# A change to a kernel

A Trainium2 kernel in raw Bass. Each change is traced through the code before it is run; then its result is given, and at the end why.

## The inputs

From the reference program:

~~~python
kernel_name = 'mk_metaformer_d2_conv_nhwc512_r4_d81c88'
~~~

The reference program's inputs, by name, type and shape:

~~~text
x: float32 [4, 32, 32, 128]
L0_conv_qkv_w: float32 [384, 128]
L0_conv_qkv_b: float32 [384]
L0_conv_proj_w: float32 [128, 128]
L0_conv_proj_b: float32 [128]
L0_ffn_router_w: float32 [128, 8]
L0_ffn_w1: float32 [8, 128, 256]
L0_ffn_w2: float32 [8, 256, 128]
L0_ffn_w3: float32 [8, 128, 256]
L1_conv_gamma: float32 [1, 1, 1, 128]
L1_conv_beta: float32 [1, 1, 1, 128]
L1_ffn_router_w: float32 [128, 8]
L1_ffn_router_b: float32 [8]
L1_ffn_w1: float32 [8, 128, 256]
L1_ffn_b1: float32 [8, 256]
L1_ffn_wg: float32 [8, 256, 256]
L1_ffn_bg: float32 [8, 256]
L1_ffn_wv: float32 [8, 256, 256]
L1_ffn_bv: float32 [8, 256]
L1_ffn_w2: float32 [8, 256, 128]
L1_ffn_b2: float32 [8, 128]
~~~

## The kernel

This version passes the check below. Parts that the changes do not touch are left out, as marked.

~~~python
import numpy as np
import concourse.bass as bass
from concourse import mybir
from contextlib import ExitStack
F32 = mybir.dt.float32
F32R = mybir.dt.float32r
BF16 = mybir.dt.bfloat16
I32, U32, U16 = mybir.dt.int32, mybir.dt.uint32, mybir.dt.uint16
ALU = mybir.AluOpType
ACT = mybir.ActivationFunctionType
AXIS_X = mybir.AxisListType.X
P = 128
TOKENS = 4 * 32 * 32
TILES = TOKENS // P
BLOCK = 512
BLOCKS = TOKENS // BLOCK
BT = BLOCK // P
WIN = 64
BW = BLOCK // WIN
HEADS, HD = 16, 8
HP = HEADS // 2
E, FF = 8, 256
FT = FF // P
UNITS = E * FT
GROUPS, MEMBERS = 4, 32
ATT_EPS, TOK_EPS, WHITEN_EPS = 1e-6, 1e-5, 1e-7
NEWTON_STEPS = 3
def constants():
    ch = np.arange(P)
    d = ch % HD
    head = ch // HD
    half = HD // 2
    inv = 1.0 / 10000.0 ** (2 * ((d % half) // 2) / half)
    n = np.arange(WIN)
    place = np.where(d[:, None] < half, n[None, :] // 8, n[None, :] % 8)
    ang = place * inv[:, None]
    cos, sin = np.cos(ang), np.sin(ang) * np.where(d % 2, 1.0, -1.0)[:, None]
    scale = HD ** -0.5
    e = np.arange(E)
    return {
        "ident": np.eye(P),
        "rope": np.concatenate([cos * scale, sin * scale, cos, sin], 1),
        "in_quad": (head[:, None] % 4 == np.arange(4)[None, :]),
        "block_mean": np.full((P, P), 1.0 / BLOCK),
        "same_group": (ch[:, None] // MEMBERS == ch[None, :] // MEMBERS),
        "minus_half": np.full((P, BT), -0.5),
        "first_wins": np.broadcast_to(E - e[None, :], (P, E)),
        "region": np.broadcast_to(REGION * e[None, :], (P, E)),
        "region_end": REGION * e[None, :] + ch[:, None],
        "up_to": np.broadcast_to((e[None, :] <= e[:, None]).reshape(1, E * E), (P, E * E)),
        "slot_no": np.broadcast_to(np.repeat(np.arange(GROUP_MAX), E + 1)[None, :], (P, GROUP_MAX * (E + 1))),
    }
def half_constants():
    one = np.uint16(0x3F80)
    return np.concatenate([np.eye(P), np.triu(np.ones((P, P)), 1), np.ones((P, P))], 1).astype(np.uint16) * one
REGION = TOKENS + P
REGION_ROWS = E * REGION + P
PAIRS = 2 * TOKENS
ROW, GATE_AT, PLACE_AT = 130, 128, 129
OUT_OF_RANGE = 1 << 20
FILL = 16
FILLS = -(-REGION_ROWS // (P * FILL))
UNIT = 8
MOE_GROUPS = (8, 16, 16, 31)
GROUP_AT = tuple(sum(MOE_GROUPS[:g]) for g in range(len(MOE_GROUPS)))
GROUP_MAX = max(MOE_GROUPS)
TILES_MOE = sum(MOE_GROUPS)
REGS = 8
RING = 16
YRING = 4
FLIGHTS = 8
CONST_AT, CONST_WIDTH = {}, 0
for _name, _table in constants().items():
    CONST_AT[_name] = (CONST_WIDTH, _table.shape[1])
    CONST_WIDTH += _table.shape[1]
SMALL_AT, SMALL_WIDTH = {}, 0
for _name, _width in (("qk_bias", 4), ("v_bias", P), ("proj_bias", P), ("router0", E), ("router1", E),
                      ("router1_bias", E), ("gamma", P), ("beta", P), ("b1", UNITS)):
    SMALL_AT[_name] = (SMALL_WIDTH, _width)
    SMALL_WIDTH += _width
PIECES = BLOCKS * BT
BLOCK_STEP = {"a_stats": -8, "a_y": -7, "T": -6, "Q": -5, "Q_turn": -4, "K": -4, "K_turn": -3, "Q0": -3, "Kb0": -2,
              "Q1": -1, "Kb1": -1, "V0": 0, "Vm0": 1, "V1": 2, "Vm1": 3, "J": 7, "J_add": 7, "stats1": 7, "rows": 8, "turn": 9}
UNIT_STEP = {"logits": 10, "route": 11, "gates": 11, "place": 12, "list": 13}
PIECE_STEP = {"S": -1, "max": 0, "sub": 0, "exp": 0, "sum": 1, "norm": 1, "PT": 2, "O": 3}
PUT_STEP = 12
SPLIT_STEP = tuple(3 * e - 6 for e in range(E))
TILE0 = PIECES + 1
FOLD_AT, FOLD_GAP = TILE0 + 28, 5
RAW_AT = 35
WARM_PIECE, WARM_BLOCK, WARM_CHAIN = 8, 6, 3
COV_STEP = {"sum0": 0, "c_stats": 0, "yc": 1, "yturn": 2, "mean": 2, "cov": 3}
HEAD1 = {0: 0, 1: 1, 2: 2, 3: 3, 4: 8, 5: 10, 6: 16, 7: 18}
ROUTE1 = (3, 5, 16, 24)
TILE1 = 8
PUT1 = {0: (4,) * 16, 1: tuple(8 + n // 2 for n in range(16)), 2: tuple(19 + n // 2 for n in range(16)),
        3: tuple(27 + n for n in range(16))}
ORDER = ("up", "Vm0", "Vm1", "O", "S", "J", "V0", "V1", "dn", "out", "xt", "ht",
         "a_y", "Kb0", "Kb1", "rows", "route", "white", "max", "sub", "J_add", "stats1", "a_stats", "Q_turn", "K_turn", "sum", "exp",
         "Q0", "Q1", "norm", "yc", "sum0", "T", "turn", "logits", "gates", "place", "list", "put",
         "PT", "Q", "K", "split", "fold_w", "fold", "c_stats", "yturn", "mean", "cov")
def tile_steps(layer, at):
    for t in range(TILES_MOE):
        T = layer * TILES_MOE + t
        if t % 2 == 0:
            yield at[t] - 1, "xt", layer * PAIRS_MOE + t // 2
        yield at[t], "up", T
        yield at[t] + 1, "ht", T
        yield at[t] + 2, "dn", T
        yield at[t] + 2, "out", T
def first_layer():
    for n in range(BLOCKS):
        for name, s in BLOCK_STEP.items():
            yield BT * n + s, name, n
    for p in range(PIECES):
        for name, s in PIECE_STEP.items():
            yield p + s, name, p
    for u in range(len(MOE_GROUPS)):
        last = BT * (2 * u + 1)
        for name, s in UNIT_STEP.items():
            yield last + s, name, 2 * u + 1 if name == "logits" else u
        for j in range(UNIT):
            for k in range(2):
                yield last + PUT_STEP + (2 * j + k if u == 3 else j), "put", (u * UNIT + j) * 2 + k
    for e in range(E):
        yield SPLIT_STEP[e], "split", e
        yield FOLD_AT + FOLD_GAP * e - 2, "fold_w", e
        yield FOLD_AT + FOLD_GAP * e, "fold", e
    yield from tile_steps(0, [TILE0 + t for t in range(TILES_MOE)])
def between():
    for i in range(BLOCKS):
        for name, s in COV_STEP.items():
            yield i + s, name, i
def second_layer():
    for i in range(BLOCKS):
        b, s, gap = BLOCKS + i, HEAD1[i], 1 if i >= 4 else 0
        yield s, "white", i
        yield s + gap + 0.1, "stats1", b
        yield s + 2 * gap + 0.2, "rows", b
        yield s + 1 + 3 * gap, "turn", b
        if b % 2:
            yield s + 1 + 4 * gap, "logits", b
    for u in range(len(MOE_GROUPS)):
        U, s = len(MOE_GROUPS) + u, ROUTE1[u]
        yield s, "route", U
        yield s, "gates", U
        yield s + (u > 0), "place", U
        yield s + (u > 0), "list", U
        for n in range(2 * UNIT):
            yield PUT1[u][n], "put", U * 2 * UNIT + n
    yield from tile_steps(1, [TILE1 + t for t in range(TILES_MOE)])
def in_order(steps):
    return [(name, i) for _, _, i, name in sorted((s, ORDER.index(name), i, name) for s, name, i in steps)]
PAIRS_MOE = (TILES_MOE + 1) // 2
LAYER0, MIDDLE, LAYER1 = in_order(first_layer()), in_order(between()), in_order(second_layer())
PAIRED = {"S": (0, 4), "PT": (6,), "Q": (6,), "K": (6,)}
COV_BANKS, UP_BANKS, WHITE_BANKS = (4, 5, 6, 7), (0, 7), (6, 4)
BANK = {"T": 2, "V0": 3, "V1": 3, "turn": 3, "O": 2, "J": 3, "logits": 2, "place": 2, "xt": 1, "ht": 5, "dn": 4, "fold": 6}
TURNS = {**PAIRED, "up": UP_BANKS, "white": WHITE_BANKS, "yturn": COV_BANKS, "mean": COV_BANKS, "cov": COV_BANKS}
SIDE, NEWTON0, NEWTON1 = 3, 6, 7
def bank_fills():
    table, needs, filled, turn, pair_end, single_end = {}, {}, [0] * 8, {}, [0] * 8, [0] * 8
    for name, i in LAYER0 + MIDDLE + LAYER1:
        if name in TURNS:
            banks = TURNS[name]
            b = banks[turn.get(banks, 0) % len(banks)]
            turn[banks] = turn.get(banks, 0) + 1
        elif name in BANK:
            b = BANK[name]
        else:
            continue
        needs[name, i] = [(b, filled[b])] if filled[b] else []
        table[name, i] = (b, filled[b])
        filled[b] += 1
        if name in PAIRED:
            pair_end[b + 1] = filled[b]
            if single_end[b + 1]:
                needs[name, i].append((b + 1, single_end[b + 1]))
                single_end[b + 1] = 0
        elif b % 2:
            single_end[b] = filled[b]
            if pair_end[b]:
                needs[name, i].append((b - 1, pair_end[b]))
                pair_end[b] = 0
    return table, needs
FILL_OF, NEEDS = bank_fills()
def build(nc, x, const, halves, small, att_w, proj_w, w13, w2_0, w1gv, w2_1, gv_bias, b2, place, out):
    ctx = ExitStack()
    with ctx:
        def sb(name, shape, dt=F32):
            return ctx.enter_context(nc.sbuf_tensor(name, shape, dt))
        def sem(name):
            return ctx.enter_context(nc.semaphore(name))
        def after(engine, semaphore, count):
            if count > 0:
                engine.wait_ge(semaphore, count)
        X = sb("X", [P, TILES, P])
        C = sb("C", [P, CONST_WIDTH])
        S = sb("S", [P, SMALL_WIDTH])
        qkv_w = sb("qkv_w", [P, 5, P])
        wo = sb("wo", [P, P])
        half = sb("half", [P, 3 * P], U16)
        before_b = half[:, P:2 * P].bitcast(BF16)
        ones_b = half[:, 2 * P:3 * P].bitcast(BF16)
        att_bias = sb("att_bias", [P, P])
        Wh = [sb(f"Wh{l}", [P, E, 2 * FF], F32R) for l in range(2)]
        Wl = [sb(f"Wl{l}", [P, E, 2 * FF], F32R) for l in range(2)]
        W2 = [sb(f"W2_{l}", [P, UNITS, P]) for l in range(2)]
        b1_share = sb("b1_share", [P, UNITS])
        w1_mean = sb("w1_mean", [P, 2, FT])
        place_c = sb("place_c", [P, 2 * TILES], U32)
        pad = sb("pad", [P, ROW])
        rows_a = sb("rows_a", [P, UNIT, 2, ROW])
        rowbuf = sb("rowbuf", [P, RING, ROW])
        xh, xl = (sb(n, [P, 2, 2 * P], F32R) for n in ("xh", "xl"))
        work = sb("work", [P, 6, BLOCK])
        yT = work[:, 0:2, :]
        sg, hh, hT = (work[:, k, :].rearrange("p (s n) -> p s n", s=2) for k in (2, 3, 4))
        raw0 = work[:, 2:4, :]
        ysb = work[:, 5, :].rearrange("p (b n) -> p b n", n=P)
        RAW = FT * (P + 2 * FF)
        spare = sb("spare", [P, UNIT * 2 * ROW])
        rows_c = spare[:, :].rearrange("p (j k n) -> p j k n", j=UNIT, k=2)
        raw1, gv_row = spare[:, 0:RAW], spare[0:E, RAW:RAW + 2 * FF]
        b2buf = spare[:, 0:RING * P].rearrange("p (b n) -> p b n", n=P)
        means = sb("means", [P, P])
        cov_acc = sb("cov_acc", [P, P])
        smax, ssum, srec = (sb(n, [P, BT, HEADS]) for n in ("smax", "ssum", "srec"))
        stats = {n: sb(f"stats_{n}", [P, BT, 6]) for n in "amc"}
        mv = {n: sb(f"mv_{n}", [P, 2, BT, 2]) for n in "amc"}
        var, rstd, nmr = ({n: sb(f"{w}_{n}", [P, 2, BT]) for n in "amc"} for w in ("var", "rstd", "nmr"))
        diag, trace, rtrace, rstrace = (sb(n, [P, 1]) for n in ("diag", "trace", "rtrace", "rstrace"))
        minus_mean = sb("minus_mean", [P, 1])
        lg1, lg2, won, prefix_q = (sb(n, [P, UNIT, E]) for n in ("lg1", "lg2", "won", "prefix_q"))
        top1, top2, first1, first2, esum, erec = (sb(n, [P, UNIT]) for n in (
            "top1", "top2", "first1", "first2", "esum", "erec"))
        expo = sb("expo", [P, UNIT, E + 1])
        chosen = sb("chosen", [P, UNIT, 2, E])
        picked = sb("picked", [P, UNIT, 2, E])
        member = sb("member", [P, UNIT + 1, E], BF16)
        where_f = sb("where_f", [P, UNIT, 2])
        where = sb("where", [P, 2, 2 * UNIT], U32)
        ends = sb("ends", [P, E], U32)
        count = sb("count", [P, 2, 2, E])
        base_e = sb("base_e", [P, E])
        part = sb("part", [1, E, E])
        full_t, left_t, cum_t, quota = (sb(n, [1, E]) for n in ("full_t", "left_t", "cum_t", "quota"))
        done_t = sb("done_t", [1, 2, 2, E])
        cum0 = sb("cum0", [1, E + 1])
        base9 = sb("base9", [1, E + 1])
        passed = sb("passed", [1, GROUP_MAX, E + 2])
        hit, row9 = (sb(n, [1, GROUP_MAX, E + 1]) for n in ("hit", "row9"))
        row_f, exp_f = sb("row_f", [1, GROUP_MAX]), sb("exp_f", [1, GROUP_MAX])
        todo = sb("todo", [1, 2 * len(MOE_GROUPS), 2, 32], I32)
        with ExitStack() as attention:
            def asb(name, shape):
                return attention.enter_context(nc.sbuf_tensor(name, shape, F32))
            ya = asb("ya", [P, BT, P])
            yaT = [work[:, k, :] for k in (4, 5)]
            Q = asb("Q", [P, BLOCK])
            Kbd = asb("Kbd", [P, BW, 4, WIN])
            On = asb("On", [P, BLOCK])
            Sx = asb("Sx", [P, 3, HEADS * WIN])
            tq, tk = asb("tq", [P, 2, BLOCK]), asb("tk", [P, 2, BLOCK])
            kr = tk[:, 0, :]
            PT = asb("PT", [P, HP, P])
            Vm = asb("Vm", [P, BW, 4, HP * HD])
        fetched = sb("fetched", [P, 4, BT, 2 * P])
        rows_b = sb("rows_b", [P, UNIT, 2, ROW])
        yc = sb("yc", [P, 2, BT, P])
        matrices = sb("matrices", [P, 8, P])
        mean_c, cov, covd, sig, N1, tmpn = (matrices[:, k, :] for k in range(6))
        Pm = matrices[:, 6:8, :]
        N2, whiten = covd, cov
        brow = sb("brow", [P, P])
        def features(i):
            return Wh[0][:, i, :].bitcast(F32)
        def on(n):
            return On if n % 2 else spare[:, 0:BLOCK]
        def sx(p):
            k = p % BT
            return Sx[:, k, :] if k < 3 else spare[:, UNIT * ROW:UNIT * ROW + HEADS * WIN]
        def con(name):
            a, w = CONST_AT[name]
            return C[:, a:a + w]
        def par(name):
            a, w = SMALL_AT[name]
            return S[:, a:a + w]
        ident = con("ident")
        bank = ctx.enter_context(nc.psum_tensor("bank", [P, 8, 512], F32))
        bank_full = [sem(f"bank_full{b}") for b in range(8)]
        bank_free = [sem(f"bank_free{b}") for b in range(8)]
        ld_const, ld_small, ld_att, ld_x0, ld_x1, ld_gv, ld_place = (sem(f"ld_{n}") for n in (
            "const", "small", "att", "x0", "x1", "gv", "place"))
        ld_w2 = [sem(f"ld_w2_{l}") for l in range(2)]
        w13_slot = [sem(f"w13_slot{k}") for k in range(2)]
        ld_raw1 = sem("ld_raw1")
        setup, pad_sb, tables_sb = sem("setup"), sem("pad_sb"), sem("tables_sb")
        w0h, w0l, w1h = sem("w0h"), sem("w0l"), sem("w1h")
        w1_ready, share_sb = sem("w1_ready"), sem("share_sb")
        abias_ps, abias_sb = sem("abias_ps"), sem("abias_sb")
        st, mv_sb, var_sb, rstd_sb, nmr_sb, y_sb = ({n: sem(f"{w}_{n}") for n in "amc"} for w in (
            "st", "mv", "var", "rstd", "nmr", "y"))
        q_t, q_m, k_t, k_r, k_bd, v_sb = (sem(n) for n in ("q_t", "q_m", "k_t", "k_r", "k_bd", "v_sb"))
        s_half, s_max, p_exp, p_sum, p_rec, p_nrm, x_bias = (sem(n) for n in (
            "s_half", "s_max", "p_exp", "p_sum", "p_rec", "p_nrm", "x_bias"))
# ... lines 307 to 319 left out
        TRACE_STEP, FIRST_STEP = 10, 13
        region = [nc.dram_tensor(f"region{l}", (REGION_ROWS, ROW), F32).ap() for l in range(2)]
        results = [nc.dram_tensor(f"results{l}", (PAIRS, P), F32).ap() for l in range(2)]
        by_token = [r.rearrange("(p t k) d -> p t (k d)", p=P, k=2) for r in results]
        def xb(i):
            return X[:, i * BT:(i + 1) * BT, :]
        def over_tiles(row):
            return row.unsqueeze(1).to_broadcast([P, BT, P])
        def unit_rows(U):
            if U < len(MOE_GROUPS):
                return (rows_a, rowbuf[:, :, :].rearrange("p (j k) n -> p j k n", k=2), rows_a, rows_c)[U]
            return rows_b if U % 2 else rows_a
        def rows_reused(engine, U):
            last = {2: 0, 4: 2, 6: 4, 7: 5}.get(U)
            if last is not None:
                engine.wait_ge(sorted_in[last], sorted_count(last))
        def sorted_count(U):
            return 16 * (2 * UNIT + (E if U == len(MOE_GROUPS) - 1 else 0))
        block = ctx.enter_context(nc.Block())
        def wait_full(engine, name, i):
            b, k = FILL_OF[name, i]
            engine.wait_ge(bank_full[b], k + 1)
            return b
        def wait_freed(engine, name, i):
            b, k = FILL_OF[name, i]
            engine.wait_ge(bank_free[b], k + 1)
        def free(name, i):
            return bank_free[FILL_OF[name, i][0]]
        def layer_of(T):
            return T // TILES_MOE
        def wait_rows(engine, T):
            k = T % FLIGHTS
            per = [16 * (1 + layer_of(t)) for t in range(k, T + 1, FLIGHTS)]
            engine.wait_ge(row_in[k], sum(per))
        def wait_written(engine, T):
            engine.wait_ge(y_out[T % FLIGHTS], 16 * (T // FLIGHTS + 1))
        def tile_values(engine, T, what, top):
            layer, t = layer_of(T), T % TILES_MOE
            g = max(k for k, at in enumerate(GROUP_AT) if at <= t)
            first = t - GROUP_AT[g]
            _, values = nc.values_load_multi_w_load_instructions(
                todo[0:1, layer * len(MOE_GROUPS) + g, what, first:first + REGS], engines=(engine,), min_val=0,
                max_val=top, skip_runtime_bounds_check_because="the list is clamped where it is made")
            return values
        raw_at = [RAW_AT + FOLD_GAP * e for e in range(E)]
        def sp_tiles(sp, layer):
            for t in range(TILES_MOE):
                T, k = layer * TILES_MOE + t, (layer * TILES_MOE + t) % RING
                if t in GROUP_AT:
                    U = layer * len(MOE_GROUPS) + GROUP_AT.index(t)
# ... lines 370 to 397 left out
        def sp_fetch(sp, layer):
            for i in range(BLOCKS):
                f = layer * BLOCKS + i
                after(sp, x_sum, 2 * (f - 3))
                sp.dma_start(fetched[:, f % 4, :, :], by_token[layer][:, i * BT:(i + 1) * BT, :])\
                    .then_inc(fetched_in[f % 4], 16)
# ... lines 404 to 433 left out
        def pool_power(s, i):
            pool = nc.gpsimd
            pool.wait_ge(var_sb[s], i + 1)
            after(pool, y_sb[s], BT * (i - 1))
            pool.tensor_tensor(rstd[s][:, i % 2, :], var[s][:, i % 2, :], con("minus_half"), ALU.pow).then_inc(rstd_sb[s], 1)
        def pool_step(name, i):
# ... lines 440 to 451 left out
            if name in ("Q0", "Q1"):
                h = int(name[1])
                at = slice(h * BLOCK // 2, (h + 1) * BLOCK // 2)
                wait_freed(pool, "Q", i)
                if i > 0:
                    wait_full(pool, "S", BT * i - 3 + 2 * h)
                pool.tensor_tensor(Q[:, at], tq[:, 0, at], tq[:, 1, at], ALU.add).then_inc(q_m, 1)
            if name == "K_turn":
                wait_freed(pool, "K", i)
# ... lines 461 to 484 left out
            if name == "out":
                T, layer = i, layer_of(i)
                wait_freed(pool, "dn", T)
                if T >= FLIGHTS:
                    wait_written(pool, T - FLIGHTS)
                at = rowbuf[:, T % RING, PLACE_AT:PLACE_AT + 1].bitcast(U32)
                pool.indirect_dma_start(results[layer], bass.IndirectOffsetOnAxis(ap=at, axis=0), ysb[:, T % YRING, :],
                                        None, bounds_check=PAIRS - 1, oob_is_err=False).then_inc(y_out[T % FLIGHTS], 16)
        def pool_put(U, n):
            pool, layer = nc.gpsimd, U // len(MOE_GROUPS)
            if n == 0:
# ... lines 496 to 499 left out
                if layer:
                    pool.wait_ge(region_set[1], 16 * FILLS)
            at = where[:, U % 2, n:n + 1]
            pool.indirect_dma_start(region[layer], bass.IndirectOffsetOnAxis(ap=at, axis=0),
                                    unit_rows(U)[:, n // 2, n % 2, :], None, bounds_check=REGION_ROWS - 1,
                                    oob_is_err=False).then_inc(sorted_in[U], 16)
# ... lines 506 to 536 left out
        def pair_width(q):
            first = 2 * (q % PAIRS_MOE)
            return P * (min(TILES_MOE, first + 2) - first)
        def act_step(name, i):
# ... lines 541 to 584 left out
            if name == "rows":
                u, rows = i // 2, unit_rows(i // 2)
                act.wait_ge(nmr_sb["m"], i + 1)
                if i % 2 == 0:
                    rows_reused(act, u)
                at = BT * (i % 2)
                for k in range(BT):
                    act.activation(rows[:, at + k, 0, 0:P], X[:, (i % BLOCKS) * BT + k, :], ACT.Identity,
                                   bias=nmr["m"][:, i % 2, k:k + 1], scale=rstd["m"][:, i % 2, k:k + 1]).then_inc(y_sb["m"], 1)
                act.wait_ge(y_sb["m"], BT * (i + 1))
                act.activation(rows[:, at:at + BT, 1, 0:P], rows[:, at:at + BT, 0, 0:P], ACT.Copy).then_inc(twin_sb, 1)
            if name == "turn":
                b = wait_full(act, "turn", i)
                act.activation(yT[:, i % 2, :], bank[:, b, :], ACT.Copy).then_inc(free("turn", i), 1)
            if name == "gates":
                act.wait_ge(diff_sb, 2 * i + 2)
                act.activation(expo[:, :, :], expo[:, :, :], ACT.Exp).then_inc(exp_sb, 1)
            if name == "xt":
                w, bias = pair_width(i), float(i // PAIRS_MOE)
                b = wait_full(act, "xt", i)
                if bias:
                    act.activation(xh[:, i % 2, 0:w], bank[:, b, 0:w], ACT.Identity, bias=bias).then_inc(xh_sb, 1)
# ... lines 607 to 634 left out
        def _(act):
            act.dma_start(qkv_w[:, :, :], att_w).then_inc(ld_att, 16)
            act.dma_start(S[:, :], small).then_inc(ld_small, 16)
            act.dma_start(wo[:, :], proj_w).then_inc(ld_att, 16)
            act.wait_ge(ld_const, 32)
            act.wait_ge(setup, 1)
            for name, i in LAYER0:
                act_step(name, i)
            for name, i in MIDDLE:
                act_step(name, i)
            for name, i in LAYER1:
                act_step(name, i)
        routed = [0]
        def mark(ins):
            ins.then_inc(route, 1)
            routed[0] += 1
            return routed[0]
        def hold(count_):
            nc.vector.wait_ge(route, count_)
        def over_experts(row):
            return row.unsqueeze(2).to_broadcast([P, UNIT, E])
        def pick_first(values, best, first, k):
            v = nc.vector
            hold(mark(v.tensor_reduce(best[:, :], values[:, :, :], AXIS_X, ALU.max)))
            hold(mark(v.tensor_tensor(won[:, :, :], values[:, :, :], over_experts(best[:, :]), ALU.is_equal)))
            hold(mark(v.tensor_tensor(won[:, :, :], won[:, :, :],
                                      con("first_wins").unsqueeze(1).to_broadcast([P, UNIT, E]), ALU.mult)))
            hold(mark(v.tensor_reduce(first[:, :], won[:, :, :], AXIS_X, ALU.max)))
            hold(mark(v.tensor_tensor(chosen[:, :, k, :], won[:, :, :], over_experts(first[:, :]), ALU.is_equal)))
        def dve_norm(s, i, block_, eps_):
            dve, v = nc.vector, nc.vector
            for k in range(BT):
                v.bn_stats(stats[s][:, k, :], X[:, block_ * BT + k, :]).then_inc(st[s], 1)
            for k in range(BT):
                dve.wait_ge(st[s], i * BT + k + 1)
                v.bn_aggr(mv[s][:, i % 2, k, :], stats[s][:, k, :]).then_inc(mv_sb[s], 1)
            dve.wait_ge(mv_sb[s], BT * (i + 1))
            after(dve, rstd_sb[s], i - 1)
            v.tensor_scalar(var[s][:, i % 2, :], mv[s][:, i % 2, :, 1], eps_, None, ALU.add).then_inc(var_sb[s], 1)
        def dve_shift(s, i):
            dve = nc.vector
            dve.wait_ge(rstd_sb[s], i + 1)
            nc.vector.scalar_tensor_tensor(out=nmr[s][:, i % 2, :], in0=mv[s][:, i % 2, :, 0], scalar=-1.0, in1=rstd[s][:, i % 2, :],
                                           op0=ALU.mult, op1=ALU.mult).then_inc(nmr_sb[s], 1)
        def rotate(name, i, dst, col, done):
            b, dve = wait_full(nc.vector, name, i), nc.vector
            for h in range(2):
                table = con("rope")[:, (col + h) * WIN:(col + h + 1) * WIN].unsqueeze(1).to_broadcast([P, BW, WIN])
                nc.vector.scalar_tensor_tensor(
                    out=dst[:, h, :].rearrange("p (w m) -> p w m", w=BW),
                    in0=bank[:, b + h, :].rearrange("p (w m) -> p w m", w=BW),
                    scalar=par("qk_bias")[:, col + h:col + h + 1], in1=table, op0=ALU.add, op1=ALU.mult)\
                    .then_inc(free(name, i) if h else done, 1)
        def dve_step(name, i):
# ... lines 689 to 709 left out
            if name == "K_turn":
                after(dve, k_bd, 8 * i)
                rotate("K", i, tk, 2, k_t)
            if name == "max":
                b = wait_full(dve, "S", i)
                v.tensor_reduce(smax[:, i % BT, :], bank[:, b:b + 2, :].rearrange("p b (h m) -> p (b h) m", m=WIN),
                                AXIS_X, ALU.max).then_inc(s_max, 1)
            if name == "sub":
                b = FILL_OF["S", i][0]
# ... lines 719 to 751 left out
            if name == "list":
                dve_list(i)
            if name == "xt":
                w, bias, b = pair_width(i), i // PAIRS_MOE, FILL_OF["xt", i][0]
                dve.wait_ge(xh_sb, i + 1)
                high = xh[:, i % 2, 0:w].bitcast(F32)
                if bias:
                    v.scalar_tensor_tensor(out=xl[:, i % 2, 0:w], in0=bank[:, b, 0:w], scalar=float(bias), in1=high,
                                           op0=ALU.add, op1=ALU.subtract).then_inc(free("xt", i), 1)
                else:
                    v.tensor_tensor(xl[:, i % 2, 0:w], bank[:, b, 0:w], high, ALU.subtract).then_inc(free("xt", i), 1)
            if name == "up":
                b = FILL_OF["up", i][0]
# ... lines 765 to 799 left out
        def dve_sum(f):
            dve, i = nc.vector, f % BLOCKS
            dve.wait_ge(fetched_in[f % 4], 16 * (f // 4 + 1))
            for k in range(2):
                if k:
                    dve.wait_ge(x_sum, 2 * f + 1)
                nc.vector.tensor_tensor(xb(i), xb(i), fetched[:, f % 4, :, k * P:(k + 1) * P], ALU.add).then_inc(x_sum, 1)
# ... lines 807 to 916 left out
            def link(ins):
                ins.then_inc(newton, 1)
                step[0] += 1
                dve.wait_ge(newton, step[0])
# ... lines 921 to 968 left out
        def pe_claim(name, i):
            for b, count_ in NEEDS[name, i]:
                nc.tensor.wait_ge(bank_free[b], count_)
            return FILL_OF[name, i][0]
        def warm(b, n):
            for _ in range(n):
                nc.tensor.matmul(bank[:, b, 0:3 * P], before_b, half[:, :].bitcast(BF16), start=True, stop=True)
        def fill_done(name, i):
            return bank_full[FILL_OF[name, i][0]]
        def pe_step(name, i):
# ... lines 979 to 1053 left out
            if name == "turn":
                b, rows, at = pe_claim("turn", i), unit_rows(i // 2), BT * (i % 2)
                if i >= BLOCKS:
                    warm(b, WARM_BLOCK)
                pe.wait_ge(y_sb["m"], BT * (i + 1))
                for k in range(BT):
                    last = nc.tensor.transpose(bank[:, b, k * P:(k + 1) * P], rows[:, at + k, 0, 0:P], ident)
                last.then_inc(fill_done("turn", i), 1)
            if name == "logits":
# ... lines 1063 to 1069 left out
            if name == "place":
# ... lines 1071 to 1077 left out
                last.then_inc(fill_done("place", i), 1)
            if name == "xt":
                b, first = pe_claim("xt", i), (i // PAIRS_MOE) * TILES_MOE + 2 * (i % PAIRS_MOE)
                for k in range(pair_width(i) // P):
                    wait_rows(pe, first + k)
                    last = nc.tensor.transpose(bank[:, b, k * P:(k + 1) * P], rowbuf[:, (first + k) % RING, 0:P], ident)
                last.then_inc(fill_done("xt", i), 1)
            if name == "up":
                layer, t = layer_of(i), i % TILES_MOE
# ... lines 1087 to 1093 left out
                if i == TILES_MOE:
                    wait_freed(pe, "fold", E - 1)
                b, pair = pe_claim("up", i), layer * PAIRS_MOE + t // 2
                wait_freed(pe, "xt", pair)
                wh, wl = (w[layer][:, bass.ds(experts[i], 1), :].rearrange("p a n -> p (a n)") for w in (Wh, Wl))
                at = slice((t % 2) * P, (t % 2 + 1) * P)
                high, low = xh[:, pair % 2, at], xl[:, pair % 2, at]
                mm(bank[:, b, :], low, wh, start=True, stop=False)
                mm(bank[:, b, :], high, wh, start=False, stop=False)
# ... lines 1103 to 1139 left out
        def pe_fold(e):
            pe, mm = nc.tensor, nc.tensor.matmul
            b = pe_claim("fold", e)
            pe.wait_ge(w1_ready, (FT + 2) * (e + 1))
            pe.wait_ge(share_sb, 2)
            for ht in range(FT):
                mm(bank[:, b, :], raw1[:, ht * P:(ht + 1) * P], raw1[:, FF + ht * 2 * FF:FF + (ht + 1) * 2 * FF],
                   start=(ht == 0), stop=False)
            mm(bank[:, b, :], ident[0:E, e:e + 1].to_broadcast([E, P]), gv_row, start=False, stop=True)\
                .then_inc(fill_done("fold", e), 1)
# ... lines 1150 to 1188 left out
def _tokens(x):
    return x.reshape(8, 8, 2, 2, 8, 2, P).transpose(5, 1, 4, 0, 3, 2, 6).reshape(P, TILES, P)
def _image(y):
    return y.reshape(2, 8, 8, 8, 2, 2, P).transpose(3, 1, 5, 4, 2, 0, 6).reshape(4, 32, 32, P)
def _columns(width, at, **arrays):
    table = np.zeros((P, width), np.float32)
    for name, a in arrays.items():
        col, w = at[name]
        table[:a.shape[0], col:col + w] = a
    return table
# ... lines 1199 to 1229 left out
def kernel(**inputs):
    import concourse.bacc as bacc
    from concourse.bass_utils import run_bass_kernel_spmd
    arrays = {k: np.ascontiguousarray(v) for k, v in _layout({k: np.asarray(v) for k, v in inputs.items()}).items()}
    nc = bacc.Bacc("TRN2", target_bir_lowering=False, num_devices=1)
    aps = {k: nc.dram_tensor(f"{k}_dram", v.shape, mybir.dt.from_np(v.dtype), kind="ExternalInput").ap() for k, v in arrays.items()}
    out = nc.dram_tensor("out_dram", (P, TILES, P), F32, kind="ExternalOutput").ap()
    build(nc, out=out, **aps)
    r = run_bass_kernel_spmd(nc, [{f"{k}_dram": v for k, v in arrays.items()}], core_ids=[0])
    return _image(r.results[0]["out_dram"])
~~~

## The check

Each version is built for the chip and then run in the instruction-level simulator with its race detector on. The run must end, and the outputs must be finite and agree with the reference within bounds. A version can fail by a data race, a semaphore race, a deadlock, NaN or inf, wrong values, a read of memory that it has not written, or a refusal by the build. The simulator fills memory that was never written with NaN and refuses most reads of bytes that still belong to an earlier tile. The race detector takes semaphore waits and drains, with what follows from them, as order. Queue order serves between TensorE's matmuls and transposes, except in the row-tile case below; on another engine it does not order a compute instruction's write after an earlier compute instruction's read, whatever the distance. It also counts as data races, when nothing orders them, two engines on one PSUM bank and 32-partition quadrant, reads included; two matmuls from different row tiles of one tiling mode into one bank and quadrant; and two Pool instructions in which different Q7 cores both read or both write the same 16 partitions, the cores being counted from each operand's start partition. A wait on an engine's compute instruction covers its earlier compute instructions. Most reads of SBUF or PSUM bytes last written under another tensor's name are refused, padding included.

## Change 1, to the kernel above

~~~diff
--- before.py
+++ after.py
@@ -103,7 +103,7 @@
     for t in range(TILES_MOE):
         T = layer * TILES_MOE + t
         if t % 2 == 0:
-            yield at[t] - 1, "xt", layer * PAIRS_MOE + t // 2
+            yield max(at[t] - 2, at[0] - 1), "xt", layer * PAIRS_MOE + t // 2
         yield at[t], "up", T
         yield at[t] + 1, "ht", T
         yield at[t] + 2, "dn", T
~~~

### Trace

1. The only hunk is in `tile_steps`: `yield at[t] - 1, "xt", ...` becomes `yield max(at[t] - 2, at[0] - 1), "xt", ...`. It touches both layers' order lists and, through them, the queues of PE, ACT and DVE. The step "xt" reads `rowbuf`, fills PSUM bank 1, writes `xh` and `xl`, and waits on `row_in`. Shapes and indices stay as they were.

2. New positions. With t = 0 the step is at[0]-1, as before. With t = 2q and q ≥ 1 it is at[0]+2q-2, one earlier. In layer 0, `TILE0` = 33, so pair 1 goes from step 34 to 33. In layer 1, `TILE1` = 8, so pair 1 goes from 9 to 8, pair 4 (tiles 8 and 9) from 15 to 14, and pair 35 (tile 70) from 77 to 76. Within a step, `ORDER` puts "up", "dn" and "out" ahead of "xt", and "put" later.

3. Is a half of `xh`/`xl` overwritten while an "up" still reads it? Pair q writes half q%2, last read by the ups of tiles 2q-4 and 2q-3. PE now runs up(2q-2), xt(q), up(2q-1), so both old readers still precede xt(q). ACT starts with `wait_full(act, "xt", i)`, and DVE waits `xh_sb` from there. MATMULs complete in program order, so that fill covers the old reads. Tile 2q-1 reads the other half. No overlap is left.

4. Is bank 1 still guarded? `bank_fills()` recomputes `FILL_OF` and `NEEDS` from the new lists, and `pe_claim` waits on them. The DVE subtraction releases with `free("xt", i)`, and "up" has `wait_freed(pe, "xt", pair)`. The "S" pairs that share bank 1 end at step 30, before xt begins at 32. The table follows the move.

5. What must happen before xt's `wait_rows(pe, first + k)` can pass? The rows of a tile come from `region`, which `pool_put` scatters, each put adding 16 to `sorted_in[U]`. `sorted_count(U)` is 16*16 = 256 for an ordinary unit. `sp_tiles` opens each group with `if t in GROUP_AT:` and its `U`; its waits are left out. Since the rows fetched are the ones put, a correct fetch of group g must follow all the puts of unit g. `GROUP_AT` is (0, 8, 24, 40).

6. Layer 0, puts against the group's first xt. Unit 1 has last = 12 and puts at 24..31, while tile 8's xt is at 39. Unit 2 puts at 32..39 and tile 24's xt is at 55. Unit 3 puts at 40..55 and tile 40's xt is at 71. Every put is queued well ahead, so nothing turns round there.

7. Layer 1, the same comparison. Unit 0 puts at step 4, and xt of tile 0 is at 7. Unit 2 puts at 19..26, and xt of tile 24 is now at 30. Unit 3 puts at 27..42, and xt of tile 40 is now at 46. Unit 1 has `tuple(8 + n // 2 for n in range(16))`: n = 14 and 15 come at step 15. Tile 8's xt was at step 15 and is now at 14. Here the puts end after the step that needs them.

8. Does a later step number on Pool matter, given that queues run apart? It does if Pool must pass something from PE first. At step 15 Pool's "out" is for tile 5 (8+5+2 = 15), ahead of "put" in `ORDER`. It opens with `wait_freed(pool, "dn", T)`, with T = 71+5 = 76. The bank 4 release follows PE's dn of T = 76, which is also at step 15.

9. The PE queue at that point is: step 14 dn(4), xt(pair index 36+4 = 40), then step 15 dn(5). xt(40) has first = 71+8 = 79 and waits for the rows of 79 and 80. Those wait for puts 14 and 15 of U = 5. Those stand behind out(76) on Pool, which waits for dn(76), which stands behind xt(40) on PE. The circle is closed.

10. Was it open before? xt(40) stood at step 15 after dn(5), so dn(76) could run, Pool's out(76) passed, and puts 14 and 15 followed. The original placement was exactly tight and the new one is one step too early. The Trainium skill's PSUM page gives MATMULs as starting and completing in program order, so dn(5) cannot overtake the waiting transpose.

11. Weighing: the halves, the bank and layer 0 hold. The circle in layer 1 does not depend on timing. The unseen part is the SP wait on `sorted_in[5]`; without it the fetch would race with the puts, so the passing version must have it in some form. The forecast is a deadlock between PE, Pool and SP at the first tile of layer 1's second group.

Verdict before the run: it deadlocks (chance of passing: 5 in 100).

### Result

The version deadlocked.

~~~text
DeadlockException: Deadlock detected!
simulate(): machine quiescent with 11 timeline(s) still parked — deadlock:
  Core 0: SP waits for PL, PL waits for DVE, DVE waits for ACT, ACT waits for PE, PE waits for SP.
  Core 0: SP is stuck at I-899 (EventSemaphore, just before kernel.py:360): sorted_in5 (Sem193) is 224 and must be >= 256. PL I-2970 (DMACopy, kernel.py:503) would add 16, but comes 4 instructions after I-2964, where PL is stuck; 1 more instruction would add to it.
  Core 0: PL is stuck at I-2964 (EventSemaphore, just before kernel.py:491): bank_free4 (Sem112) is 101 and must be >= 102. DVE I-7339 (TensorScalarPtr, kernel.py:775) would add 1, but comes 4 instructions after I-7332, where DVE is stuck; 66 more instructions would add to it.
  Core 0: DVE is stuck at I-7332 (TensorScalarPtr, kernel.py:759): xh_sb (Sem212) is 40 and must be >= 41. ACT I-4836 (Activation, kernel.py:606) would add 1, but ACT is stuck at it; 31 more instructions would add to it.
  Core 0: ACT is stuck at I-4836 (Activation, kernel.py:606): bank_full1 (Sem101) is 40 and must be >= 41. PE I-14345 (Matmult, kernel.py:1083) would add 1, but comes 1 instruction after I-14343, where PE is stuck; 31 mo
~~~

## Trying a fix

Steps 7 to 9 found this: `sorted_in5` at 224 is 14 puts of the 16 that make 256, and PL I-2964 is out(76) waiting on `bank_free4`. `PUT1[1]` must end before Pool's step-15 "out". The message is cut after PE's line begins.

~~~diff
--- before.py
+++ after.py
@@ -94,5 +94,5 @@
 ROUTE1 = (3, 5, 16, 24)
 TILE1 = 8
-PUT1 = {0: (4,) * 16, 1: tuple(8 + n // 2 for n in range(16)), 2: tuple(19 + n // 2 for n in range(16)),
+PUT1 = {0: (4,) * 16, 1: tuple(7 + n // 2 for n in range(16)), 2: tuple(19 + n // 2 for n in range(16)),
         3: tuple(27 + n for n in range(16))}
 ORDER = ("up", "Vm0", "Vm1", "O", "S", "J", "V0", "V1", "dn", "out", "xt", "ht",
~~~

Puts 14 and 15 now sit at step 14 behind out(75), whose dn(75) precedes xt(40) on PE by `ORDER`, so the circle opens and every earlier transpose stays. The first put moves to step 7, still after "list" at step 6. Later groups keep their margin. The remaining risk is a left-out wait at the start of a put or in SP's fetches, but the whole order moves consistently by one step. Chance of passing: 88 in 100.

The patched version passed the check.

The run confirms that with `7 + n // 2` the last two puts pass before the moved "xt", though not on a chip, where the patched version was not run. The patch cures the fault and keeps every "xt" where the change put it. It gives up one step of slack: "list" is at step 6 and the first put now at step 7. Keeping only pair 40 at step 15, in `tile_steps`, is another place to mend; that was not run. Two sentences of the try need correcting. The message is cut within ACT's line, so PE's own line is not printed at all. And the patch moves only the 16 puts of layer 1's unit 1 by one step; the rest of the order stays where it was.

## Why change 1 failed

The rule is in the code's own queue orders and waits, and the message shows it: a wait must not stand on one queue ahead of work that the instructions it waits for need first. Before the change, "dn" and "out" of T = 76 stood ahead of "xt" within step 15 by `ORDER`, so Pool could pass. A chip would likely hang too: the Trainium skill's hang guide lists unsatisfiable semaphore waits as a usual cause.

The trace in hindsight. The forecast was right. Steps 7 to 9 decided it, and they hold. Step 9 closes the circle through PE's "dn" alone; the message shows DVE and ACT in the ring as well, with DVE parked at "xt" before the instruction that would raise `bank_free4`. Steps 5 and 11 rested on SP's left-out wait, and the message settles it as a wait for `sorted_in5` to reach 256. Step 4 has a wrong number: the "S" fills alternate between the pairs at banks 0 and 4, so the last one on bank 1 is piece 30 at step 29, and piece 31 at step 30 is on banks 4 and 5. Its conclusion about bank 1 is not affected. The patched version passes with puts 14 and 15 at step 14, which agrees with step 10's reading that one step was missing.

To carry over. When a step in a static schedule is moved earlier, compare it with the last step of every producer it waits for through other engines, and check what those producers queue behind; here the original order had no step to spare.
